# A change to a kernel

A Trainium2 kernel in Tile for eight cores. Each change is traced through the code before it is run; then its result is given, and at the end why.

## The inputs

From the reference program:

~~~python
kernel_name = 'mk_adaln_d1_jaxref_r8_0b6c38'
~~~

The reference program's inputs, by name, type and shape, before any split over the cores:

~~~text
L0_attn_x: bfloat16 [8, 512, 256]
L0_attn_W_Q: bfloat16 [16, 128, 256]
L0_attn_W_K: bfloat16 [16, 128, 256]
L0_attn_W_V: bfloat16 [16, 128, 256]
L0_attn_W_O: bfloat16 [16, 256, 128]
L0_ffn_Wg: bfloat16 [256, 8]
L0_ffn_bg: bfloat16 [8]
L0_ffn_Wgate: bfloat16 [6, 256, 128]
L0_ffn_bgate: bfloat16 [6, 128]
L0_ffn_Wup: bfloat16 [6, 256, 128]
L0_ffn_bup: bfloat16 [6, 128]
L0_ffn_Wdown: bfloat16 [6, 128, 256]
L0_ffn_bdown: bfloat16 [6, 256]
L0_ffn_Ws_up: bfloat16 [256, 256]
L0_ffn_bs_up: bfloat16 [256]
L0_ffn_Ws_down: bfloat16 [256, 256]
L0_ffn_bs_down: bfloat16 [256]
L0_c: bfloat16 [8, 256]
L0_wmod: bfloat16 [256, 1536]
~~~

## The kernel

This version passes the check below.

~~~python
import math
import concourse.bass as bass
import concourse.tile as tile
from concourse import mybir
from concourse.libnrt import ArmIdentity, get_dma_mask_from_physical
F32 = mybir.dt.float32
BF = mybir.dt.bfloat16
ACT = mybir.ActivationFunctionType
ALU = mybir.AluOpType
AX = mybir.AxisListType
POOL = mybir.EngineType.Pool
NH, DH, D, S = 16, 128, 256, 512
NT = 4
NE, H = 6, 128
SCALE = 1.0 / math.sqrt(DH)
EPS = 1e-5
def input_shard_spec():
    b = ("core_a", "core_b", "hbm")
    return {"L0_attn_x": (b, None, None), "L0_c": (b, None)}
def kernel(tc: tile.TileContext, ins: dict, outs: list) -> None:
    nc = tc.nc
    out = outs[0]
    x = ins["L0_attn_x"]
    with (
        tc.sbuf_pool(name="const", bufs=1) as cst,
        tc.sbuf_pool(name="work", bufs=3) as wk,
        tc.psum_pool(name="ps", bufs=8) as ps,
    ):
        xs = cst.tile([128, NT, D], BF, name="xs")
        rows = cst.tile([14, 128], BF, name="rows")
        wmod = cst.tile([128, 2, 6 * D], BF, name="wmod")
        wq = cst.tile([128, NH, D], BF, name="wq")
        wk_ = cst.tile([128, NH, D], BF, name="wk")
        wv = cst.tile([128, NH, D], BF, name="wv")
        wo = cst.tile([128, NH, 2, 128], BF, name="wo")
        wg = cst.tile([128, 2, 8], BF, name="wg")
        bg = cst.tile([1, 8], BF, name="bg")
        wga = cst.tile([128, 2, NE, H], BF, name="wga")
        wup = cst.tile([128, 2, NE, H], BF, name="wup")
        wsu = cst.tile([128, 2, 2 * H], BF, name="wsu")
        wdn = cst.tile([128, NE + 2, D], BF, name="wdn")
        bdn = cst.tile([8, D], BF, name="bdn")
        xr = x[0].rearrange("(t p) d -> p t d", p=128)
        cT = cst.tile([128, 2], BF, name="cT")
        nc.sync.dma_start(out=xs[:, 0:2, :], in_=xr[:, 0:2, :])
        nc.scalar.dma_start(out=xs[:, 2:4, :], in_=xr[:, 2:4, :])
        nc.scalar.dma_start(out=cT[:], in_=ins["L0_c"][0].rearrange("(k p) -> p k", p=128))
        wmr = ins["L0_wmod"].rearrange("(k p) n -> p k n", p=128)
        wqr = ins["L0_attn_W_Q"].rearrange("h e d -> e h d")
        wkr = ins["L0_attn_W_K"].rearrange("h e d -> e h d")
        wvr = ins["L0_attn_W_V"].rearrange("h e d -> e h d")
        wor = ins["L0_attn_W_O"].rearrange("h (p k) e -> p h k e", k=2)
        def load_qkv(a, b):
            nc.sync.dma_start(out=wq[:, a:b], in_=wqr[:, a:b])
            nc.sync.dma_start(out=wk_[:, a:b], in_=wkr[:, a:b])
            nc.sync.dma_start(out=wv[:, a:b], in_=wvr[:, a:b])
        nc.sync.dma_start(out=wq[:, 0:2], in_=wqr[:, 0:2])
        nc.sync.dma_start(out=wmod[:, :, 0:2 * D], in_=wmr[:, :, 0:2 * D])
        nc.sync.dma_start(out=wk_[:, 0:2], in_=wkr[:, 0:2])
        nc.sync.dma_start(out=wv[:, 0:2], in_=wvr[:, 0:2])
        load_qkv(2, 4)
        nc.sync.dma_start(out=wmod[:, :, 2 * D:], in_=wmr[:, :, 2 * D:])
        nc.sync.dma_start(out=wo[:, 0:4], in_=wor[:, 0:4])
        for a in range(4, 16, 4):
            load_qkv(a, a + 4)
            nc.sync.dma_start(out=wo[:, a:a + 4], in_=wor[:, a:a + 4])
            if a == 4:
                nc.sync.dma_start(out=rows[0:6, :], in_=ins["L0_ffn_bgate"][:, :])
                nc.sync.dma_start(out=rows[6:12, :], in_=ins["L0_ffn_bup"][:, :])
                nc.sync.dma_start(out=rows[12:14, :], in_=ins["L0_ffn_bs_up"][:].rearrange("(a b) -> a b", a=2))
        nc.sync.dma_start(out=wg[:], in_=ins["L0_ffn_Wg"].rearrange("(k p) n -> p k n", p=128))
        nc.sync.dma_start(out=bg[:], in_=ins["L0_ffn_bg"][None, :])
        for k in range(2):
            nc.sync.dma_start(out=wga[:, k], in_=ins["L0_ffn_Wgate"].rearrange("n (k p) h -> k p n h", p=128)[k])
            nc.sync.dma_start(out=wup[:, k], in_=ins["L0_ffn_Wup"].rearrange("n (k p) h -> k p n h", p=128)[k])
        nc.sync.dma_start(out=wsu[:], in_=ins["L0_ffn_Ws_up"].rearrange("(k p) n -> p k n", p=128))
        nc.sync.dma_start(out=wdn[:, 0:NE], in_=ins["L0_ffn_Wdown"].rearrange("n p d -> p n d"))
        nc.sync.dma_start(out=wdn[:, NE:], in_=ins["L0_ffn_Ws_down"].rearrange("(n p) d -> p n d", p=128))
        ident = cst.tile([128, 128], BF, name="ident")
        nc.gpsimd.memset(ident[:], 1.0)
        nc.gpsimd.affine_select(ident[:], ident[:], [[1, 128]], ALU.is_equal, 0.0, base=0, channel_multiplier=-1)
        mhalf = cst.tile([128, NT], F32, name="mhalf")
        nc.gpsimd.memset(mhalf[:], -0.5)
        nc.gpsimd.memset(bdn[:], 0.0)
        nc.sync.dma_start(out=bdn[0:6, :], in_=ins["L0_ffn_bdown"][:, :])
        nc.sync.dma_start(out=bdn[6:7, :], in_=ins["L0_ffn_bs_down"][None, :])
        ones = cst.tile([128, 128], BF, name="ones")
        nc.vector.memset(ones[:], 1.0)
        shift = cst.tile([128, 1], F32, name="shift")
        nc.vector.memset(shift[:], -18.0)
        V = cst.tile([128, NT, NH, 130], BF, name="V")
        sel = cst.tile([8, NE, 128], BF, name="sel")
        def layernorm(src, tiles, dst_bf, name):
            ln_apply(src, tiles, dst_bf, ln_stats(src, tiles, name))
        def ln_stats(src, tiles, name):
            n = len(tiles)
            st = wk.tile([128, n, 6], F32, name="st" + name, tag="st")
            mv = wk.tile([128, n, 2], F32, name="mv" + name, tag="mv")
            rs = wk.tile([128, n], F32, name="rs" + name, tag="rs")
            for i, t in enumerate(tiles):
                nc.vector.bn_stats(st[:, i, :], src[:, t, :])
                nc.vector.bn_aggr(mv[:, i, :], st[:, i, :])
            nc.vector.tensor_scalar(rs[:], mv[:, :, 1], EPS, None, ALU.add)
            nc.gpsimd.tensor_tensor(rs[:], rs[:], mhalf[:, 0:n], ALU.pow)
            return mv, rs
        def ln_apply(src, tiles, dst_bf, stats):
            mv, rs = stats
            for i, t in enumerate(tiles):
                nc.vector.tensor_scalar(dst_bf[:, i, :], src[:, t, :], mv[:, i, 0:1], rs[:, i:i + 1],
                                        ALU.subtract, ALU.mult)
        sc_e = cst.tile([128, 2], F32, name="sc_e")
        sc_r = cst.tile([128, 2], F32, name="sc_r")
        sc_f = cst.tile([128, 2], F32, name="sc_f")
        scT = cst.tile([128, 2, 3], BF, name="scT")
        mod = cst.tile([128, 12], F32, name="mod")
        diag = cst.tile([128, 4, 128], BF, name="diag")
        gb = cst.tile([128, D], BF, name="gb")
        rt = cst.tile([128, 14], F32, name="rt")
        def silu_c():
            nc.scalar.activation(sc_e[:], cT[:], ACT.Exp, scale=-1.0)
            nc.vector.tensor_scalar(sc_e[:], sc_e[:], 1.0, None, ALU.add)
            nc.vector.reciprocal(sc_r[:], sc_e[:])
            nc.vector.tensor_tensor(scT[:, :, 0], cT[:], sc_r[:], ALU.mult)
        def mod_h():
            m_ps = ps.tile([128, 4], F32, name="m_psh", tag="b")
            for j in range(4):
                for k in range(2):
                    nc.tensor.matmul(m_ps[:, j:j + 1], wmod[:, k, j * 128:(j + 1) * 128], scT[:, k, 0:1],
                                     start=(k == 0), stop=(k == 1 and j < 2))
                if j >= 2:
                    nc.tensor.matmul(m_ps[:, j:j + 1], ones[0:1, :], ones[0:1, 0:1], start=False, stop=True)
            nc.vector.tensor_copy(mod[:, 0:4], m_ps[:])
        def silu_split():
            nc.vector.tensor_tensor(sc_f[:], cT[:], sc_r[:], ALU.mult)
            for i in range(3):
                if i:
                    nc.vector.tensor_copy(scT[:, :, i], sc_f[:])
                if i < 2:
                    nc.vector.tensor_tensor(sc_f[:], sc_f[:], scT[:, :, i], ALU.subtract)
        def mod_rest():
            m_ps = ps.tile([128, 8, 3], F32, name="m_psr", tag="b")
            for j in range(4, 12):
                for k in range(2):
                    if j < 6:
                        w = wmod[:, k, 2 * D:3 * D].rearrange("a (p j) -> a j p", j=2)[:, j - 4, :]
                    else:
                        c = (j + 4 if j < 8 else j - 2) * 128
                        w = wmod[:, k, c:c + 128]
                    nc.tensor.matmul(m_ps[:, j - 4, :], w, scT[:, k, :], start=(k == 0), stop=(k == 1))
            nc.vector.tensor_reduce(mod[:, 4:12], m_ps[:], AX.X, ALU.add)
            sg = cst.tile([128, 4], F32, name="gsign")
            m = mod[:, 4:8]
            nc.vector.tensor_scalar(sg[:], m, 0.0, 2.0, ALU.is_ge, ALU.mult)
            nc.vector.tensor_scalar(sg[:], sg[:], -1.0, None, ALU.add)
            nc.vector.tensor_tensor(m, m, sg[:], ALU.mult)
            nc.vector.tensor_scalar(m, m, 0.25, None, ALU.max)
            nc.vector.tensor_tensor(m, m, sg[:], ALU.mult)
            for k in range(4):
                nc.vector.tensor_scalar(diag[:, k, :], ident[:], mod[:, 4 + k:5 + k], None, ALU.mult)
            nc.vector.tensor_scalar(mod[:, 10:12], mod[:, 10:12], 1.0, None, ALU.add)
        def gb_row():
            g_ps = ps.tile([128, D], F32, name="g_ps", tag="b")
            for k in range(2):
                nc.tensor.matmul(g_ps[:, k * 128:(k + 1) * 128], ones[:], diag[:, 2 + k, :], start=True, stop=True)
            nc.vector.tensor_copy(gb[:], g_ps[:])
            rt_ps = ps.tile([128, 14], BF, name="rt_ps", tag="b")
            nc.tensor.transpose(rt_ps[:], rows[:], ident[0:14, 0:14])
            nc.vector.tensor_copy(rt[:], rt_ps[:])
        hn = cst.tile([128, NT, D], BF, name="hn")
        hT = cst.tile([128, 2, S], BF, name="hT")
        wdg = wdn
        bdg = bdn
        def LN1_a():
            layernorm(xs, [0, 1], hn, "1a")
            layernorm(xs, [2, 3], hn[:, 2:4, :], "1b")
        def LN1_b():
            for hf in range(2):
                c = slice(hf * 256, hf * 256 + 256)
                tps = [ps.tile([128, 256], BF, name=f"tp{k}{hf}", tag="b") for k in range(2)]
                for k in range(2):
                    for i in range(2):
                        nc.tensor.transpose(tps[k][:, i * 128:(i + 1) * 128], hn[:, hf * 2 + i, k * 128:(k + 1) * 128],
                                            ident[:])
                nc.scalar.activation(hT[:, 0, c], tps[0][:], ACT.Identity, bias=mod[:, 0:1], scale=mod[:, 2:3])
                nc.vector.tensor_scalar(hT[:, 1, c], tps[1][:], mod[:, 3:4], mod[:, 1:2], ALU.mult, ALU.add)
        WT = cst.tile([128, NH, 3, 2, 128], BF, name="WT")
        WoT = cst.tile([128, NH, D], BF, name="WoT")
        QT = cst.tile([128, NH, S], BF, name="QT")
        KT = cst.tile([128, NH, S], BF, name="KT")
        zT = cst.tile([128, NH, S], BF, name="zT")
        def weights(h):
            tp = ps.tile([128, 6, 128], BF, name=f"wt{h}", tag="b")
            for m, w in enumerate((wq, wk_, wv)):
                for k in range(2):
                    nc.tensor.transpose(tp[:, m * 2 + k, :], w[:, h, k * 128:(k + 1) * 128], ident[:])
            if h < 2:
                nc.scalar.activation(WT[:, h], tp[:], ACT.Copy)
            else:
                nc.vector.tensor_copy(WT[:, h], tp[:])
        def weights_o(h):
            tp = ps.tile([128, 2, 128], F32, name=f"wot{h}", tag="b")
            for k in range(2):
                nc.tensor.matmul(tp[:, k, :], wo[:, h, k, :], diag[:, k, :], start=True, stop=True)
            nc.vector.tensor_copy(WoT[:, h, :].rearrange("e (p k) -> e k p", k=2), tp[:])
        def proj(h):
            for m, dst, eng in ((0, QT, "a"), (1, KT, "a")):
                p_ps = ps.tile([128, S], F32, name=f"qk{h}_{m}", tag="b")
                for k in range(2):
                    nc.tensor.matmul(p_ps[:], WT[:, h, m, k, :], hT[:, k, :], start=(k == 0), stop=(k == 1))
                if eng == "a":
                    nc.scalar.activation(dst[:, h, :], p_ps[:], ACT.Copy)
                else:
                    nc.vector.tensor_copy(dst[:, h, :], p_ps[:])
        def projv(h):
            for t2 in range(2):
                p_ps = ps.tile([128, 2, 2, 128], F32, name=f"v{h}_{t2}", tag="b")
                for i in range(2):
                    t = t2 * 2 + i
                    for k in range(2):
                        nc.tensor.matmul(p_ps[:, i], hT[:, k, t * 128:(t + 1) * 128], WT[:, h:h + 2, 2, k, :],
                                         start=(k == 0), stop=(k == 1))
                nc.scalar.activation(V[:, t2 * 2:t2 * 2 + 2, h:h + 2, 0:128], p_ps[:], ACT.Copy)
        rls = cst.tile([128, NH, NT], F32, name="rls")
        pts = {}
        zs = {}
        def scores(h, half):
            q0 = half * 256
            for bi, kts in enumerate([[0, 1]] if half == 0 else [[0, 1], [2, 3]]):
                n = 512 if (half == 1 and bi == 0) else 384
                s_ps = ps.tile([128, n], F32, name=f"s{h}_{half}_{bi}", tag="b")
                P = wk.tile([128, n], BF, name=f"p{h}_{half}_{bi}", tag=f"P{n}_{bi}", bufs=4)
                off = 0
                for kt in kts:
                    lo = max(q0, kt * 128)
                    w = q0 + 256 - lo
                    nc.tensor.matmul(s_ps[:, off:off + w], KT[:, h, kt * 128:(kt + 1) * 128], QT[:, h, lo:lo + w],
                                     start=True, stop=True)
                    for t in range(lo // 128, half * 2 + 2):
                        pts[(h, kt, t)] = P[:, off + t * 128 - lo:off + t * 128 - lo + 128]
                    off += w
                nc.scalar.activation(P[:], s_ps[:], ACT.Exp, bias=shift[:], scale=SCALE)
                if n == 384:
                    dg = P[:].rearrange("p (a b) -> p a b", a=3)[:, 0::2, :]
                    nc.gpsimd.affine_select(dg, dg, [[0, 2], [1, 128]], ALU.is_ge, 0.0, base=0, channel_multiplier=-1)
        def pv(h, half):
            z_ps = ps.tile([128, 2, 130], F32, name=f"z{h}_{half}", tag="b")
            for i in range(2):
                t = half * 2 + i
                for kt in range(t + 1):
                    nc.tensor.matmul(z_ps[:, i, 0:129], pts.pop((h, kt, t)), V[:, kt, h, 0:129], start=(kt == 0), stop=(kt == t))
            rl = rls[:, h, half * 2:half * 2 + 2]
            nc.vector.reciprocal(rl, z_ps[:, :, 128])
            z = wk.tile([128, 2, 128], BF, name=f"zz{h}_{half}", tag="zz", bufs=3)
            nc.vector.tensor_tensor(z[:], z_ps[:, :, 0:128], rl[:, :, None].broadcast_to([128, 2, 128]), ALU.mult)
            zs[(h, half)] = z
        def ztrans(h, half):
            t_ps = ps.tile([128, 256], BF, name=f"zt{h}_{half}", tag="b")
            z = zs.pop((h, half))
            for i in range(2):
                nc.tensor.transpose(t_ps[:, i * 128:(i + 1) * 128], z[:, i, :], ident[:])
            nc.vector.tensor_copy(zT[:, h, half * 256:half * 256 + 256], t_ps[:])
        acc = {}
        def wout(h, half):
            if h == 0:
                acc[half] = ps.tile([128, 2, D], F32, name=f"o{half}", tag="b")
            for i in range(2):
                t = half * 2 + i
                nc.tensor.matmul(acc[half][:, i, :], zT[:, h, t * 128:(t + 1) * 128], WoT[:, h, :],
                                 start=(h == 0 and i == 0), stop=(h == NH - 1), skip_group_check=True)
            if h == NH - 1:
                for i in range(2):
                    t = half * 2 + i
                    nc.vector.tensor_tensor(x2[:, t, :], acc[half][:, i, :], xs[:, t, :], ALU.add)
        x2 = cst.tile([128, NT, D], F32, name="x2")
        ws = [cst.tile([128, 2, 8], BF, name=f"w{i}") for i in range(2)]
        for i in range(2):
            nc.vector.memset(ws[i][:], 1.0)
        h2T_ = [cst.tile([128, 2, 256], BF, name=f"h2T{i}") for i in range(2)]
        hid_ = [cst.tile([128, NE + 2, 256], BF, name=f"hid{i}") for i in range(2)]
        wT_ = [cst.tile([8, 256], BF, name=f"wT{i}") for i in range(2)]
        st2, h2Ts, wTs = {}, {}, {}
        def ln2_stats(half):
            st2[half] = ln_stats(x2, [half * 2, half * 2 + 1], f"2{half}")
            h2Ts[half] = h2T_[half]
        def ln2_norm(half):
            hn2 = wk.tile([128, 2, D], BF, name=f"hn2_{half}", tag="hn2", bufs=2)
            ln_apply(x2, [half * 2, half * 2 + 1], hn2, st2[half])
            st2[half] = hn2, h2T_[half]
        def ln2_a(half):
            ln2_stats(half)
            ln2_norm(half)
        def ln2_b(half):
            hn2, h2T = st2[half]
            for k in range(2):
                tp = ps.tile([128, 2, 256], BF, name=f"tp2{half}_{k}", tag="b")
                for i in range(2):
                    nc.tensor.transpose(tp[:, k, i * 128:(i + 1) * 128], hn2[:, i, k * 128:(k + 1) * 128], ident[:])
                if k == 0:
                    nc.scalar.activation(h2T[:, k, :], tp[:, k, :], ACT.Identity, bias=mod[:, 8:9], scale=mod[:, 10:11])
                else:
                    nc.vector.tensor_scalar(h2T[:, k, :], tp[:, k, :], mod[:, 11:12], mod[:, 9:10], ALU.mult, ALU.add)
        def router_a(half):
            h2T = h2Ts[half]
            gt_ps = ps.tile([128, 2, 8], F32, name=f"gt{half}", tag="b")
            for i in range(2):
                for k in range(2):
                    nc.tensor.matmul(gt_ps[:, i, :], h2T[:, k, i * 128:(i + 1) * 128], wg[:, k, :],
                                     start=(k == 0), stop=False)
                nc.tensor.matmul(gt_ps[:, i, :], ones[0:1, :], bg[:], start=False, stop=True)
            gl = wk.tile([128, 2, 8], F32, name=f"gl{half}", tag="gl")
            srt = wk.tile([128, 2, 8], F32, name=f"srt{half}", tag="srt")
            msk = wk.tile([128, 2, 8], F32, name=f"msk{half}", tag="msk")
            sm = wk.tile([128, 2], F32, name=f"sm{half}", tag="sm")
            for i in range(2):
                nc.vector.max(srt[:, i, :], gt_ps[:, i, :])
            nc.vector.tensor_tensor(gl[:], gt_ps[:], srt[:, :, 0:1].broadcast_to([128, 2, 8]), ALU.subtract)
            nc.scalar.activation(gl[:], gl[:], ACT.Tanh, scale=0.5)
            nc.vector.tensor_tensor(msk[:], gt_ps[:], srt[:, :, 5:6].broadcast_to([128, 2, 8]), ALU.is_ge)
            st2[half] = gl, msk, sm
        def router_c(half):
            gl, msk, sm = st2[half]
            nc.vector.scalar_tensor_tensor(msk[:], gl[:], 1.0, msk[:], ALU.add, ALU.mult)
            nc.vector.tensor_scalar(gl[:], gl[:], -1.0, 1.0, ALU.mult, ALU.add)
            nc.vector.reciprocal(gl[:], gl[:])
            nc.vector.tensor_tensor(gl[:], msk[:], gl[:], ALU.mult)
            nc.vector.tensor_reduce(sm[:], gl[:], AX.X, ALU.add)
            nc.vector.reciprocal(sm[:], sm[:])
            nc.vector.tensor_tensor(ws[half][:, :, 0:6], gl[:, :, 0:6], sm[:, :, None].broadcast_to([128, 2, 6]), ALU.mult)
        def router_b(half):
            w = ws[half]
            w_ps = ps.tile([8, 256], BF, name=f"wps{half}", tag="b")
            for i in range(2):
                nc.tensor.transpose(w_ps[:, i * 128:(i + 1) * 128], w[:, i, :], ident[:])
            wT = wT_[half]
            nc.vector.tensor_copy(wT[:], w_ps[:])
            wTs[half] = wT
        y = hn
        fst = {}
        def ffn_gu(half, n, later=None):
            if n == 0:
                fst[half] = hid_[half]
            hid, h2T = fst[half], h2Ts[half]
            gu = ps.tile([128, 2, 256], F32, name=f"gu{half}_{n}", tag="b")
            if n < NE:
                for j, w in enumerate((wga, wup)):
                    for k in range(2):
                        nc.tensor.matmul(gu[:, j], w[:, k, n, :], h2T[:, k, :], start=(k == 0), stop=(k == 1))
                sg = wk.tile([128, 256], BF, name=f"sg{half}_{n}", tag="sg")
                nc.scalar.activation(sg[:], gu[:, 0], ACT.Silu, bias=rt[:, n:n + 1])
                def product():
                    nc.vector.scalar_tensor_tensor(hid[:, n, :], gu[:, 1], rt[:, 6 + n:7 + n], sg[:], ALU.add, ALU.mult)
                if later is None:
                    product()
                else:
                    later.append(product)
            else:
                for j in range(2):
                    for k in range(2):
                        nc.tensor.matmul(gu[:, j], wsu[:, k, j * 128:(j + 1) * 128], h2T[:, k, :],
                                         start=(k == 0), stop=(k == 1))
                for j in range(2):
                    nc.scalar.activation(hid[:, NE + j, :], gu[:, j], ACT.Silu, bias=rt[:, 12 + j:13 + j])
        def ffn_w(half, n):
            wb = ps.tile([128, 2, 256], F32, name=f"wb{half}_{n}", tag="b")
            for j in range(2):
                nc.tensor.matmul(wb[:, j], sel[:, n + j, :], wTs[half][:], start=True, stop=True)
            wbs = wk.tile([128, 2, 256], BF, name=f"wbs{half}_{n}", tag="wbs", bufs=3)
            nc.scalar.activation(wbs[:], wb[:], ACT.Copy)
            h = fst[half][:, n:n + 2, :]
            nc.vector.tensor_tensor(h, h, wbs[:], ALU.mult)
        def ffn_down(half, i):
            hid, wT = fst[half], wTs[half]
            y_ps = ps.tile([128, D], F32, name=f"y{half}_{i}", tag="b")
            order = [NE, NE + 1] + list(range(NE))
            for n in order:
                nc.tensor.matmul(y_ps[:], hid[:, n, i * 128:(i + 1) * 128], wdg[:, n, :], start=(n == NE), stop=False)
            nc.tensor.matmul(y_ps[:], wT[:, i * 128:(i + 1) * 128], bdg[:], start=False, stop=True)
            nc.vector.tensor_tensor(y[:, half * 2 + i, :], y_ps[:], x2[:, half * 2 + i, :], ALU.add)
        def row_check():
            ok = wk.tile([128, 2, NH * NT], BF, name="ok", tag="ok", bufs=1)
            r = rls[:].rearrange("p a b -> p (a b)")
            nc.gpsimd.tensor_scalar(ok[:, 0], r, 1e-22, None, ALU.is_ge)
            nc.gpsimd.tensor_scalar(ok[:, 1], r, 1e22, None, ALU.is_le)
            return ok
        def row_total(ok):
            c_ps = ps.tile([1, 2 * NH * NT], F32, name="c_ps", tag="b")
            nc.tensor.matmul(c_ps[:], ones[:, 0:1], ok[:].rearrange("p a b -> p (a b)"), start=True, stop=True)
            flag = cst.tile([1, 1], mybir.dt.int32, name="flag")
            with nc.allow_low_precision("an exact integer count"):
                nc.vector.tensor_reduce(flag[:], c_ps[:], AX.X, ALU.add)
            return flag
        def safe_attention():
            with tc.For_i(0, NH) as h:
                hs = bass.ds(h, 1)
                for t in range(NT):
                    n = (t + 1) * 128
                    s_ps = ps.tile([128, n], F32, name=f"fs{t}", tag="b")
                    nc.tensor.matmul(s_ps[:], QT[:, hs, t * 128:n], KT[:, hs, 0:n], start=True, stop=True)
                    sm = x2[:, t % 2 * 2:t % 2 * 2 + 2, :].rearrange("p a b -> p (a b)")
                    nc.scalar.activation(sm[:, 0:n], s_ps[:], ACT.Copy, scale=SCALE)
                    nc.gpsimd.affine_select(sm[:, n - 128:n], sm[:, n - 128:n], [[-1, 128]], ALU.is_ge, -1e9, base=0,
                                            channel_multiplier=1)
                    mx = wk.tile([128, 2], F32, name=f"fmx{t}", tag="fmx", bufs=1)
                    nc.vector.tensor_reduce(mx[:, 0:1], sm[:, 0:n], AX.X, ALU.max)
                    nc.vector.tensor_scalar(sm[:, 0:n], sm[:, 0:n], mx[:, 0:1], None, ALU.subtract)
                    nc.scalar.activation(sm[:, 0:n], sm[:, 0:n], ACT.Exp, accum_out=mx[:, 1:2])
                    nc.vector.reciprocal(mx[:, 1:2], mx[:, 1:2])
                    P = wk.tile([128, S], BF, name=f"fp{t}", tag="P512_0", bufs=4)
                    nc.vector.tensor_scalar(P[:, 0:n], sm[:, 0:n], mx[:, 1:2], None, ALU.mult)
                    t_ps = ps.tile([128, n], BF, name=f"ft{t}", tag="b")
                    for kt in range(t + 1):
                        nc.tensor.transpose(t_ps[:, kt * 128:(kt + 1) * 128], P[:, kt * 128:(kt + 1) * 128], ident[:])
                    PT = wk.tile([128, S], BF, name=f"fpt{t}", tag="P512_0", bufs=4)
                    nc.vector.tensor_copy(PT[:, 0:n], t_ps[:])
                    z_ps = ps.tile([128, 128], F32, name=f"fz{t}", tag="b")
                    for kt in range(t + 1):
                        nc.tensor.matmul(z_ps[:], V[:, kt, hs, 0:128], PT[:, kt * 128:(kt + 1) * 128],
                                         start=(kt == 0), stop=(kt == t))
                    nc.vector.tensor_copy(zT[:, hs, t * 128:n], z_ps[:])
        def redo():
            safe_attention()
            for half in range(2):
                for h in range(NH):
                    wout(h, half)
                ln2_a(half)
                ln2_b(half)
                if half == 0:
                    router_a(0)
                    router_c(0)
                    router_b(0)
                    for n in range(NE + 1):
                        ffn_gu(0, n)
                    for n in range(0, NE, 2):
                        ffn_w(0, n)
        def prep_ffn(n):
            if n < NE + 2:
                nc.gpsimd.tensor_tensor(wdg[:, n], wdn[:, n], gb[:], ALU.mult)
            else:
                nc.gpsimd.tensor_tensor(bdg[:], bdn[:], gb[0:8, :], ALU.mult)
        gath = cst.tile([128, 7, NT, D], BF, name="gath")
        def warm(name, n, cols=256):
            d_ps = ps.tile([128, cols], F32, name="warm" + name, tag="b")
            for i in range(n):
                nc.tensor.matmul(d_ps[:].rearrange("p (a b) -> p a b", b=128), ones[:],
                                 ones[:, None, :].broadcast_to([128, cols // 128, 128]), start=True, stop=True)
        def at(f, h, *a):
            if 0 <= h < NH:
                f(h, *a)
        nc.gpsimd.memset(V[:, :, 0:2, 128:130], 1.0)
        with tc.manual_schedule(engines={mybir.EngineType.PE, POOL}):
            silu_c()
            LN1_a()
            warm("a", 21)
            weights(0)
            weights(1)
            mod_h()
            warm("b", 4)
            LN1_b()
            nc.gpsimd.memset(V[:, :, 2:NH, 128:130], 1.0)
            warm("d", 4)
            proj(0)
            projv(0)
            silu_split()
            weights(2)
            proj(1)
            mod_rest()
            for h in range(NH + 5):
                at(weights, h + 3)
                at(weights_o, h - 2)
                at(scores, h, 0)
                if h % 2 == 1:
                    at(projv, h + 1)
                at(pv, h - 1, 0)
                at(proj, h + 2)
                at(ztrans, h - 2, 0)
                at(wout, h - 4, 0)
                if h == 1:
                    nc.gpsimd.memset(sel[:], 1.0)
                if h == 2:
                    nc.gpsimd.affine_select(sel[:], sel[:], [[1, NE], [0, 128]], ALU.is_equal, 0.0, base=0,
                                            channel_multiplier=-1)
                if h == 5:
                    gb_row()
                if 8 <= h < 17:
                    prep_ffn(h - 8)
                if h >= NH:
                    at(scores, h - NH, 1)
                    at(pv, h - NH - 2, 1)
                    at(ztrans, h - NH - 3, 1)
            ln2_a(0)
            for h in range(5, NH + 1):
                at(scores, h, 1)
                at(pv, h - 2, 1)
                at(ztrans, h - 3, 1)
                at(wout, h - 5, 1)
                if h == 9:
                    ln2_b(0)
                if h == 11:
                    router_a(0)
                    router_c(0)
                if h == 14:
                    router_b(0)
        with tc.manual_schedule(engines={mybir.EngineType.PE, POOL, mybir.EngineType.DVE, mybir.EngineType.Activation}):
            ffn_gu(0, 0)
            wout(12, 1)
            pv(15, 1)
            ztrans(14, 1)
            ffn_gu(0, 1)
            wout(13, 1)
            ztrans(15, 1)
            ok = row_check()
            wout(14, 1)
            ffn_gu(0, 2)
            wout(15, 1)
            ffn_w(0, 0)
            ln2_stats(1)
            ffn_gu(0, 3)
            ffn_w(0, 2)
            ffn_gu(0, 4)
            ln2_norm(1)
            ffn_gu(0, 5)
            flag = row_total(ok)
            ffn_gu(0, 6)
            warm("c", 8)
            ln2_b(1)
            ffn_w(0, 4)
            warm("e", 4)
        total = nc.values_load(flag[0:1, 0:1], min_val=0, max_val=256 * NH * NT,
                               skip_runtime_bounds_check_because="two tests of 128 * NH * NT rows")
        with tc.If(total != 256 * NH * NT, preferred_fallthrough_block=False):
            redo()
        with tc.manual_schedule(engines={mybir.EngineType.PE, POOL, mybir.EngineType.DVE, mybir.EngineType.Activation}):
            ffn_gu(1, 0)
            router_a(1)
            ffn_down(0, 0)
            ffn_gu(1, 1)
            ffn_gu(1, 2)
            router_c(1)
            ffn_gu(1, 3)
            ffn_gu(1, 4)
            router_b(1)
            ffn_gu(1, 5)
            ffn_w(1, 0)
            ffn_w(1, 2)
            ffn_down(0, 1)
            ffn_gu(1, 6)
            ffn_w(1, 4)
            for i in range(2):
                ffn_down(1, i)
        arms = [ArmIdentity(k, n=128) for k in range(128)]
        by_logical = {a.logical: a.pa for a in arms}
        pieces = [(0, 1), (1, 2), (2, 3), (3, 4)]
        with tc.collective(replica_groups=[list(range(8))], shared_outs=[gath[:]], sems=len(pieces)) as cc:
            for arm in tc.SwitchCoreId([POOL, mybir.EngineType.SP], n=128):
                r = arm.logical % 8
                base = arm.logical - r
                dst = by_logical[base]
                for (t0, t1), recv in zip(pieces, cc.sems):
                    if r == 0:
                        inc = sum(bin(get_dma_mask_from_physical(by_logical[base + k].phys, dst.phys)).count("1")
                                  for k in range(1, 8))
                        cc.wait_entry_barrier(synchronizes=[gath[:, :, t0:t1, :]])
                        cc.wait_inc(recv, inc, acquire=[gath[:, :, t0:t1, :]])
                        nc.sync.dma_start(out=out[0, t0 * 128:t1 * 128].rearrange("(t p) d -> p t d", p=128),
                                          in_=y[:, t0:t1, :])
                        for t in range(t0, t1):
                            nc.sync.dma_start(out=out[1:8, t * 128:(t + 1) * 128].rearrange("r p d -> p r d"),
                                              in_=gath[:, :, t, :])
                    else:
                        cc.remote_dma(gath[:, r - 1, t0:t1, :], y[:, t0:t1, :], remote_sem=recv, pid=dst.pnc,
                                      routing_id=dst.rid,
                                      dma_engine_mask=get_dma_mask_from_physical(arm.pa.phys, dst.phys))
~~~

## The check

Each version is built for the chip and then run in the instruction-level simulator with its race detector on. The run must end, and the outputs must be finite and agree with the reference within bounds. A version can fail by a data race, a semaphore race, a deadlock, NaN or inf, wrong values, a read of memory that it has not written, or a refusal by the build. The simulator fills memory that was never written with NaN and refuses most reads of bytes that still belong to an earlier tile. Tile gives a tile its slot at its first write; tiles of one tag take their slots in the order in which the code first writes them, while other ready work may be reordered; a deadlock over slots is found when the kernel is built.

## Change 1, to the kernel above

~~~diff
--- before.py
+++ after.py
@@ -11,6 +11,7 @@
 POOL = mybir.EngineType.Pool
 NH, DH, D, S = 16, 128, 256, 512
 NT = 4
+TS = ((0, 1, 2), (3,))
 NE, H = 6, 128
 SCALE = 1.0 / math.sqrt(DH)
 EPS = 1e-5
@@ -224,98 +225,109 @@
         pts = {}
         zs = {}
         def scores(h, half):
-            q0 = half * 256
-            for bi, kts in enumerate([[0, 1]] if half == 0 else [[0, 1], [2, 3]]):
-                n = 512 if (half == 1 and bi == 0) else 384
+            q0, q1 = TS[half][0] * 128, TS[half][-1] * 128 + 128
+            for bi, kts in enumerate(((0,), (1, 2)) if half == 0 else ((0, 1, 2, 3),)):
+                n = sum(q1 - max(q0, kt * 128) for kt in kts)
                 s_ps = ps.tile([128, n], F32, name=f"s{h}_{half}_{bi}", tag="b")
                 P = wk.tile([128, n], BF, name=f"p{h}_{half}_{bi}", tag=f"P{n}_{bi}", bufs=4)
-                off = 0
+                off, dg = 0, []
                 for kt in kts:
                     lo = max(q0, kt * 128)
-                    w = q0 + 256 - lo
+                    w = q1 - lo
                     nc.tensor.matmul(s_ps[:, off:off + w], KT[:, h, kt * 128:(kt + 1) * 128], QT[:, h, lo:lo + w],
                                      start=True, stop=True)
-                    for t in range(lo // 128, half * 2 + 2):
+                    for t in range(lo // 128, q1 // 128):
                         pts[(h, kt, t)] = P[:, off + t * 128 - lo:off + t * 128 - lo + 128]
+                    if lo == kt * 128:
+                        dg.append(off // 128)
                     off += w
                 nc.scalar.activation(P[:], s_ps[:], ACT.Exp, bias=shift[:], scale=SCALE)
-                if n == 384:
-                    dg = P[:].rearrange("p (a b) -> p a b", a=3)[:, 0::2, :]
-                    nc.gpsimd.affine_select(dg, dg, [[0, 2], [1, 128]], ALU.is_ge, 0.0, base=0, channel_multiplier=-1)
+                d = P[:].rearrange("p (a b) -> p a b", b=128)[:, dg[0]:dg[-1] + 1:max(1, dg[-1] - dg[0]), :]
+                nc.gpsimd.affine_select(d, d, [[0, len(dg)], [1, 128]], ALU.is_ge, 0.0, base=0, channel_multiplier=-1)
+        def group(h, half):
+            if half == 0:
+                return [(h, t) for t in TS[0]], rls[:, h, 0:3], zT[:, h, 0:384]
+            return [(h, 3), (h + 1, 3)], rls[:, h:h + 2, 3], zT[:, h:h + 2, 384:512]
         def pv(h, half):
-            z_ps = ps.tile([128, 2, 130], F32, name=f"z{h}_{half}", tag="b")
-            for i in range(2):
-                t = half * 2 + i
+            items, rl, _ = group(h, half)
+            n = len(items)
+            z_ps = ps.tile([128, n, 130], F32, name=f"z{h}_{half}", tag="b")
+            for i, (g, t) in enumerate(items):
                 for kt in range(t + 1):
-                    nc.tensor.matmul(z_ps[:, i, 0:129], pts.pop((h, kt, t)), V[:, kt, h, 0:129], start=(kt == 0), stop=(kt == t))
-            rl = rls[:, h, half * 2:half * 2 + 2]
+                    nc.tensor.matmul(z_ps[:, i, 0:129], pts.pop((g, kt, t)), V[:, kt, g, 0:129], start=(kt == 0),
+                                     stop=(kt == t))
             nc.vector.reciprocal(rl, z_ps[:, :, 128])
-            z = wk.tile([128, 2, 128], BF, name=f"zz{h}_{half}", tag="zz", bufs=3)
-            nc.vector.tensor_tensor(z[:], z_ps[:, :, 0:128], rl[:, :, None].broadcast_to([128, 2, 128]), ALU.mult)
+            z = wk.tile([128, n, 128], BF, name=f"zz{h}_{half}", tag=f"zz{half}", bufs=3)
+            nc.vector.tensor_tensor(z[:], z_ps[:, :, 0:128], rl[:, :, None].broadcast_to([128, n, 128]), ALU.mult)
             zs[(h, half)] = z
         def ztrans(h, half):
-            t_ps = ps.tile([128, 256], BF, name=f"zt{h}_{half}", tag="b")
+            items, _, dst = group(h, half)
+            n = len(items)
+            t_ps = ps.tile([128, n, 128], BF, name=f"zt{h}_{half}", tag="b")
             z = zs.pop((h, half))
-            for i in range(2):
-                nc.tensor.transpose(t_ps[:, i * 128:(i + 1) * 128], z[:, i, :], ident[:])
-            nc.vector.tensor_copy(zT[:, h, half * 256:half * 256 + 256], t_ps[:])
+            for i in range(n):
+                nc.tensor.transpose(t_ps[:, i, :], z[:, i, :], ident[:])
+            nc.vector.tensor_copy(dst.rearrange("p (a b) -> p a b", b=128) if half == 0 else dst, t_ps[:])
         acc = {}
         def wout(h, half):
             if h == 0:
-                acc[half] = ps.tile([128, 2, D], F32, name=f"o{half}", tag="b")
-            for i in range(2):
-                t = half * 2 + i
-                nc.tensor.matmul(acc[half][:, i, :], zT[:, h, t * 128:(t + 1) * 128], WoT[:, h, :],
-                                 start=(h == 0 and i == 0), stop=(h == NH - 1), skip_group_check=True)
+                for t in TS[half][0::2]:
+                    n = min(2, TS[half][-1] + 1 - t)
+                    a = ps.tile([128, n, D], F32, name=f"o{t}", tag="b")
+                    for i in range(n):
+                        acc[t + i] = a[:, i, :], i == 0
+            for t in TS[half]:
+                a, first = acc[t]
+                nc.tensor.matmul(a, zT[:, h, t * 128:(t + 1) * 128], WoT[:, h, :],
+                                 start=(h == 0 and first), stop=(h == NH - 1), skip_group_check=True)
             if h == NH - 1:
-                for i in range(2):
-                    t = half * 2 + i
-                    nc.vector.tensor_tensor(x2[:, t, :], acc[half][:, i, :], xs[:, t, :], ALU.add)
+                for t in TS[half]:
+                    nc.vector.tensor_tensor(x2[:, t, :], acc[t][0], xs[:, t, :], ALU.add)
         x2 = cst.tile([128, NT, D], F32, name="x2")
-        ws = [cst.tile([128, 2, 8], BF, name=f"w{i}") for i in range(2)]
+        TN = [len(t) for t in TS]
+        ws = [cst.tile([128, TN[i], 8], BF, name=f"w{i}") for i in range(2)]
         for i in range(2):
             nc.vector.memset(ws[i][:], 1.0)
-        h2T_ = [cst.tile([128, 2, 256], BF, name=f"h2T{i}") for i in range(2)]
-        hid_ = [cst.tile([128, NE + 2, 256], BF, name=f"hid{i}") for i in range(2)]
-        wT_ = [cst.tile([8, 256], BF, name=f"wT{i}") for i in range(2)]
-        st2, h2Ts, wTs = {}, {}, {}
+        h2T_ = [cst.tile([128, 2, TN[i] * 128], BF, name=f"h2T{i}") for i in range(2)]
+        hid_ = [cst.tile([128, NE + 2, TN[i] * 128], BF, name=f"hid{i}") for i in range(2)]
+        wT_ = [cst.tile([8, TN[i] * 128], BF, name=f"wT{i}") for i in range(2)]
+        st2 = {}
         def ln2_stats(half):
-            st2[half] = ln_stats(x2, [half * 2, half * 2 + 1], f"2{half}")
-            h2Ts[half] = h2T_[half]
+            st2[half] = ln_stats(x2, TS[half], f"2{half}")
         def ln2_norm(half):
-            hn2 = wk.tile([128, 2, D], BF, name=f"hn2_{half}", tag="hn2", bufs=2)
-            ln_apply(x2, [half * 2, half * 2 + 1], hn2, st2[half])
-            st2[half] = hn2, h2T_[half]
+            hn2 = wk.tile([128, TN[half], D], BF, name=f"hn2_{half}", tag=f"hn2{half}", bufs=1)
+            ln_apply(x2, TS[half], hn2, st2[half])
+            st2[half] = hn2
         def ln2_a(half):
             ln2_stats(half)
             ln2_norm(half)
         def ln2_b(half):
-            hn2, h2T = st2[half]
+            hn2, h2T = st2[half], h2T_[half]
+            tps = []
             for k in range(2):
-                tp = ps.tile([128, 2, 256], BF, name=f"tp2{half}_{k}", tag="b")
-                for i in range(2):
-                    nc.tensor.transpose(tp[:, k, i * 128:(i + 1) * 128], hn2[:, i, k * 128:(k + 1) * 128], ident[:])
-                if k == 0:
-                    nc.scalar.activation(h2T[:, k, :], tp[:, k, :], ACT.Identity, bias=mod[:, 8:9], scale=mod[:, 10:11])
-                else:
-                    nc.vector.tensor_scalar(h2T[:, k, :], tp[:, k, :], mod[:, 11:12], mod[:, 9:10], ALU.mult, ALU.add)
+                tp = ps.tile([128, TN[half] * 128], BF, name=f"tp2{half}_{k}", tag="b")
+                tps.append(tp)
+                for i in range(TN[half]):
+                    nc.tensor.transpose(tp[:, i * 128:(i + 1) * 128], hn2[:, i, k * 128:(k + 1) * 128], ident[:])
+            nc.scalar.activation(h2T[:, 0, :], tps[0][:], ACT.Identity, bias=mod[:, 8:9], scale=mod[:, 10:11])
+            nc.vector.tensor_scalar(h2T[:, 1, :], tps[1][:], mod[:, 11:12], mod[:, 9:10], ALU.mult, ALU.add)
         def router_a(half):
-            h2T = h2Ts[half]
-            gt_ps = ps.tile([128, 2, 8], F32, name=f"gt{half}", tag="b")
-            for i in range(2):
+            h2T, n = h2T_[half], TN[half]
+            gt_ps = ps.tile([128, n, 8], F32, name=f"gt{half}", tag="b")
+            for i in range(n):
                 for k in range(2):
                     nc.tensor.matmul(gt_ps[:, i, :], h2T[:, k, i * 128:(i + 1) * 128], wg[:, k, :],
                                      start=(k == 0), stop=False)
                 nc.tensor.matmul(gt_ps[:, i, :], ones[0:1, :], bg[:], start=False, stop=True)
-            gl = wk.tile([128, 2, 8], F32, name=f"gl{half}", tag="gl")
-            srt = wk.tile([128, 2, 8], F32, name=f"srt{half}", tag="srt")
-            msk = wk.tile([128, 2, 8], F32, name=f"msk{half}", tag="msk")
-            sm = wk.tile([128, 2], F32, name=f"sm{half}", tag="sm")
-            for i in range(2):
+            gl = wk.tile([128, n, 8], F32, name=f"gl{half}", tag=f"gl{half}", bufs=1)
+            srt = wk.tile([128, n, 8], F32, name=f"srt{half}", tag=f"srt{half}", bufs=1)
+            msk = wk.tile([128, n, 8], F32, name=f"msk{half}", tag=f"msk{half}", bufs=1)
+            sm = wk.tile([128, n], F32, name=f"sm{half}", tag=f"sm{half}", bufs=1)
+            for i in range(n):
                 nc.vector.max(srt[:, i, :], gt_ps[:, i, :])
-            nc.vector.tensor_tensor(gl[:], gt_ps[:], srt[:, :, 0:1].broadcast_to([128, 2, 8]), ALU.subtract)
+            nc.vector.tensor_tensor(gl[:], gt_ps[:], srt[:, :, 0:1].broadcast_to([128, n, 8]), ALU.subtract)
             nc.scalar.activation(gl[:], gl[:], ACT.Tanh, scale=0.5)
-            nc.vector.tensor_tensor(msk[:], gt_ps[:], srt[:, :, 5:6].broadcast_to([128, 2, 8]), ALU.is_ge)
+            nc.vector.tensor_tensor(msk[:], gt_ps[:], srt[:, :, 5:6].broadcast_to([128, n, 8]), ALU.is_ge)
             st2[half] = gl, msk, sm
         def router_c(half):
             gl, msk, sm = st2[half]
@@ -325,57 +337,49 @@
             nc.vector.tensor_tensor(gl[:], msk[:], gl[:], ALU.mult)
             nc.vector.tensor_reduce(sm[:], gl[:], AX.X, ALU.add)
             nc.vector.reciprocal(sm[:], sm[:])
-            nc.vector.tensor_tensor(ws[half][:, :, 0:6], gl[:, :, 0:6], sm[:, :, None].broadcast_to([128, 2, 6]), ALU.mult)
+            nc.vector.tensor_tensor(ws[half][:, :, 0:6], gl[:, :, 0:6],
+                                    sm[:, :, None].broadcast_to([128, TN[half], 6]), ALU.mult)
         def router_b(half):
-            w = ws[half]
-            w_ps = ps.tile([8, 256], BF, name=f"wps{half}", tag="b")
-            for i in range(2):
-                nc.tensor.transpose(w_ps[:, i * 128:(i + 1) * 128], w[:, i, :], ident[:])
-            wT = wT_[half]
-            nc.vector.tensor_copy(wT[:], w_ps[:])
-            wTs[half] = wT
+            w_ps = ps.tile([8, TN[half] * 128], BF, name=f"wps{half}", tag="b")
+            for i in range(TN[half]):
+                nc.tensor.transpose(w_ps[:, i * 128:(i + 1) * 128], ws[half][:, i, :], ident[:])
+            nc.vector.tensor_copy(wT_[half][:], w_ps[:])
         y = hn
-        fst = {}
-        def ffn_gu(half, n, later=None):
-            if n == 0:
-                fst[half] = hid_[half]
-            hid, h2T = fst[half], h2Ts[half]
-            gu = ps.tile([128, 2, 256], F32, name=f"gu{half}_{n}", tag="b")
+        def ffn_gu(half, n):
+            hid, h2T, N = hid_[half], h2T_[half], TN[half] * 128
+            if half == 0:
+                gu = [ps.tile([128, N], F32, name=f"gu{half}_{n}_{j}", tag="b")[:] for j in range(2)]
+            else:
+                t = ps.tile([128, 2, N], F32, name=f"gu{half}_{n}", tag="b")
+                gu = [t[:, 0], t[:, 1]]
+            for j in range(2):
+                for k in range(2):
+                    w = (wga, wup)[j][:, k, n, :] if n < NE else wsu[:, k, j * 128:(j + 1) * 128]
+                    nc.tensor.matmul(gu[j], w, h2T[:, k, :], start=(k == 0), stop=(k == 1))
             if n < NE:
-                for j, w in enumerate((wga, wup)):
-                    for k in range(2):
-                        nc.tensor.matmul(gu[:, j], w[:, k, n, :], h2T[:, k, :], start=(k == 0), stop=(k == 1))
-                sg = wk.tile([128, 256], BF, name=f"sg{half}_{n}", tag="sg")
-                nc.scalar.activation(sg[:], gu[:, 0], ACT.Silu, bias=rt[:, n:n + 1])
-                def product():
-                    nc.vector.scalar_tensor_tensor(hid[:, n, :], gu[:, 1], rt[:, 6 + n:7 + n], sg[:], ALU.add, ALU.mult)
-                if later is None:
-                    product()
-                else:
-                    later.append(product)
+                sg = wk.tile([128, N], BF, name=f"sg{half}_{n}", tag=f"sg{half}", bufs=2)
+                nc.scalar.activation(sg[:], gu[0], ACT.Silu, bias=rt[:, n:n + 1])
+                nc.vector.scalar_tensor_tensor(hid[:, n, :], gu[1], rt[:, 6 + n:7 + n], sg[:], ALU.add, ALU.mult)
             else:
                 for j in range(2):
-                    for k in range(2):
-                        nc.tensor.matmul(gu[:, j], wsu[:, k, j * 128:(j + 1) * 128], h2T[:, k, :],
-                                         start=(k == 0), stop=(k == 1))
-                for j in range(2):
-                    nc.scalar.activation(hid[:, NE + j, :], gu[:, j], ACT.Silu, bias=rt[:, 12 + j:13 + j])
+                    nc.scalar.activation(hid[:, NE + j, :], gu[j], ACT.Silu, bias=rt[:, 12 + j:13 + j])
         def ffn_w(half, n):
-            wb = ps.tile([128, 2, 256], F32, name=f"wb{half}_{n}", tag="b")
-            for j in range(2):
-                nc.tensor.matmul(wb[:, j], sel[:, n + j, :], wTs[half][:], start=True, stop=True)
-            wbs = wk.tile([128, 2, 256], BF, name=f"wbs{half}_{n}", tag="wbs", bufs=3)
+            m, N = (1, 3)[half], TN[half] * 128
+            wb = ps.tile([128, m, N], F32, name=f"wb{half}_{n}", tag="b")
+            for j in range(m):
+                nc.tensor.matmul(wb[:, j], sel[:, n + j, :], wT_[half][:], start=True, stop=True)
+            wbs = wk.tile([128, m, N], BF, name=f"wbs{half}_{n}", tag="wbs", bufs=3)
             nc.scalar.activation(wbs[:], wb[:], ACT.Copy)
-            h = fst[half][:, n:n + 2, :]
+            h = hid_[half][:, n:n + m, :]
             nc.vector.tensor_tensor(h, h, wbs[:], ALU.mult)
         def ffn_down(half, i):
-            hid, wT = fst[half], wTs[half]
+            hid, wT, t = hid_[half], wT_[half], TS[half][i]
             y_ps = ps.tile([128, D], F32, name=f"y{half}_{i}", tag="b")
             order = [NE, NE + 1] + list(range(NE))
             for n in order:
                 nc.tensor.matmul(y_ps[:], hid[:, n, i * 128:(i + 1) * 128], wdg[:, n, :], start=(n == NE), stop=False)
             nc.tensor.matmul(y_ps[:], wT[:, i * 128:(i + 1) * 128], bdg[:], start=False, stop=True)
-            nc.vector.tensor_tensor(y[:, half * 2 + i, :], y_ps[:], x2[:, half * 2 + i, :], ALU.add)
+            nc.vector.tensor_tensor(y[:, t, :], y_ps[:], x2[:, t, :], ALU.add)
         def row_check():
             ok = wk.tile([128, 2, NH * NT], BF, name="ok", tag="ok", bufs=1)
             r = rls[:].rearrange("p a b -> p (a b)")
@@ -430,7 +434,7 @@
                     router_b(0)
                     for n in range(NE + 1):
                         ffn_gu(0, n)
-                    for n in range(0, NE, 2):
+                    for n in range(NE):
                         ffn_w(0, n)
         def prep_ffn(n):
             if n < NE + 2:
@@ -483,48 +487,59 @@
                     gb_row()
                 if 8 <= h < 17:
                     prep_ffn(h - 8)
-                if h >= NH:
-                    at(scores, h - NH, 1)
-                    at(pv, h - NH - 2, 1)
-                    at(ztrans, h - NH - 3, 1)
+                if h >= NH and h % 2 == 0:
+                    scores(h - NH, 1)
+                    scores(h - NH + 1, 1)
+                    if h - NH >= 2:
+                        pv(h - NH - 2, 1)
+                    if h - NH >= 4:
+                        ztrans(h - NH - 4, 1)
             ln2_a(0)
-            for h in range(5, NH + 1):
-                at(scores, h, 1)
-                at(pv, h - 2, 1)
-                at(ztrans, h - 3, 1)
-                at(wout, h - 5, 1)
-                if h == 9:
+            for h in range(6, NH, 2):
+                scores(h, 1)
+                scores(h + 1, 1)
+                pv(h - 2, 1)
+                ztrans(h - 4, 1)
+                if h >= 8:
+                    wout(h - 8, 1)
+                    wout(h - 7, 1)
+                if h == 8:
                     ln2_b(0)
-                if h == 11:
+                if h == 10:
                     router_a(0)
                     router_c(0)
                 if h == 14:
                     router_b(0)
         with tc.manual_schedule(engines={mybir.EngineType.PE, POOL, mybir.EngineType.DVE, mybir.EngineType.Activation}):
+            wout(8, 1)
+            wout(9, 1)
+            ztrans(12, 1)
             ffn_gu(0, 0)
+            pv(14, 1)
+            wout(10, 1)
+            wout(11, 1)
+            ok = row_check()
+            ffn_gu(0, 1)
+            ztrans(14, 1)
             wout(12, 1)
-            pv(15, 1)
-            ztrans(14, 1)
-            ffn_gu(0, 1)
             wout(13, 1)
-            ztrans(15, 1)
-            ok = row_check()
+            ffn_w(0, 0)
+            ffn_gu(0, 2)
             wout(14, 1)
-            ffn_gu(0, 2)
             wout(15, 1)
-            ffn_w(0, 0)
             ln2_stats(1)
+            ffn_w(0, 1)
             ffn_gu(0, 3)
             ffn_w(0, 2)
+            ln2_norm(1)
             ffn_gu(0, 4)
-            ln2_norm(1)
+            flag = row_total(ok)
+            ffn_w(0, 3)
+            ln2_b(1)
             ffn_gu(0, 5)
-            flag = row_total(ok)
+            ffn_w(0, 4)
             ffn_gu(0, 6)
-            warm("c", 8)
-            ln2_b(1)
-            ffn_w(0, 4)
-            warm("e", 4)
+            ffn_w(0, 5)
         total = nc.values_load(flag[0:1, 0:1], min_val=0, max_val=256 * NH * NT,
                                skip_runtime_bounds_check_because="two tests of 128 * NH * NT rows")
         with tc.If(total != 256 * NH * NT, preferred_fallthrough_block=False):
@@ -532,21 +547,20 @@
         with tc.manual_schedule(engines={mybir.EngineType.PE, POOL, mybir.EngineType.DVE, mybir.EngineType.Activation}):
             ffn_gu(1, 0)
             router_a(1)
+            ffn_gu(1, 1)
+            router_c(1)
+            ffn_gu(1, 2)
             ffn_down(0, 0)
-            ffn_gu(1, 1)
-            ffn_gu(1, 2)
-            router_c(1)
             ffn_gu(1, 3)
             ffn_gu(1, 4)
+            ffn_gu(1, 5)
+            ffn_gu(1, 6)
+            ffn_down(0, 1)
             router_b(1)
-            ffn_gu(1, 5)
             ffn_w(1, 0)
-            ffn_w(1, 2)
-            ffn_down(0, 1)
-            ffn_gu(1, 6)
-            ffn_w(1, 4)
-            for i in range(2):
-                ffn_down(1, i)
+            ffn_w(1, 3)
+            ffn_down(0, 2)
+            ffn_down(1, 0)
         arms = [ArmIdentity(k, n=128) for k in range(128)]
         by_logical = {a.logical: a.pa for a in arms}
         pieces = [(0, 1), (1, 2), (2, 3), (3, 4)]
~~~

### Trace

1. Hunks in order.
   - `TS = ((0,1,2),(3,))` replaces the two equal halves.
   - `scores`: two s/P tiles for half 0, one for half 1; tags P384_0, P384_1, P512_0; a mask block list `dg`.
   - `group`, `pv`, `ztrans`: three tiles of one head, or tile 3 of two heads; tags zz0, zz1; slices of rls and zT.
   - `wout`: accumulators o0, o2, o3.
   - ws, h2T_, hid_, wT_ are resized by `TN`; the dicts h2Ts, wTs, fst go.
   - ln2 and router: tags hn2{half}, gl/srt/msk/sm{half}, bufs=1.
   - `ffn_gu`: two PSUM tiles for half 0; `ffn_w`: one expert or three.
   - `redo`, the main loop, the block before the If and the block after it are reordered.

2. `scores`, half 0: q0=0, q1=384. For bi=0, kts (0,): n=384, lo=0, dg=[0], and the slice `[0:1:1]` is one block. For bi=1, kts (1,2): widths 256 and 128, n=384, offsets 0 and 256, dg=[0,2], slice `0:3:2`, two blocks. Half 1: four widths of 128, n=512; only kt=3 meets `lo == kt * 128`, at off 384, so dg=[3], slice `3:4:1`. Is a causal block left unmasked? Diagonals (0,0), (1,1), (2,2), (3,3) are all selected, and the other blocks have kt<t. The keys in `pts` are kt=0 with t=0..2, kt=1 with t=1,2, kt=2 with t=2, then kt=0..3 with t=3: ten, as `pv` pops. The PSUM tiles take 1536 and 2048 bytes, one bank each.

3. `pv`, half 0: z_ps is 3*130*4=1560 bytes. Each later group starts with `start=(kt == 0)`, which clears the bits of the whole bank. The Trainium skill's PSUM page says that bits are cleared and data is not, and the earlier group in that bank has finished, so its sums stand. Half 1 writes `rls[:, h:h+2, 3]` from `z_ps[:, :, 128]`, [128,2] both. Over h=0,2,..,14 that fills t=3 of every head, and half 0 fills t=0..2, so `row_check` reads 64 written columns.

4. `ztrans`: half 0 views zT[:, h, 0:384] as [128,3,128]; half 1 has zT[:, h:h+2, 384:512], [128,2,128]. Both match t_ps, whose 768 and 512 bytes fit a bank.

5. `wout`: `TS[0][0::2]` is (0,2), giving o0 with n=2 and o2 with n=1; half 1 gives o3 alone. At h=0, t=0 starts o0, t=1 does not start, t=2 starts its own bank. Could t=1 add to old data? The start of t=0 cleared the bits of that bank, so the first write of t=1 overwrites, as the PSUM page describes. Two banks are held until head 15 instead of one. In the loop the other tiles are each evacuated by the function that writes them, so six banks remain for PE in code order, and no tile needs a seventh live.

6. Order of half 1. The loop ends at h=20: h=16 writes scores 0,1; h=18 scores 2,3 and pv 0; h=20 scores 4,5, pv 2, ztrans 0. Next h=6: scores 6,7, pv 4, ztrans 2. Do the four P512_0 slots suffice? At scores 6 the live heads are 4 and 5; with 6 and 7 there are four, and pv 4 frees two before scores 8. At h=8: ztrans 4, wout 0,1, whose zT came from ztrans 0. At h=14: scores 14,15, pv 12, ztrans 10, wout 6,7. The block then runs wout 8,9 (ztrans 8 came at h=12), ztrans 12, pv 14, wout 10,11, ztrans 14, wout 12..15. Each head is summed once, after its transpose. zz1 has at most two or three tiles live.

7. `row_check` stands after `pv(14, 1)`, the last writer of rls. `ln2_stats(1)` follows wout 15, which writes x2 tile 3.

8. FFN, half 0: each gu tile is 384*4=1536 bytes, two banks per call, read at once by Silu and the product. `sg0` has two slots. `ffn_w` with m=1 is called for 0..5, each after its `ffn_gu`; with m=3 it is called at 0 and 3 for half 1, after gu 0..5 and `router_b(1)`. wb is 1536 bytes in both cases. `redo` runs `for n in range(NE)`, matching m=1. Do removed names survive? `h2Ts`, `wTs`, `fst` and `later` have no remaining use in the functions changed, and no other printed function names them.

9. `st2`: `ln2_norm` stores hn2 and `ln2_b` reads it; `router_a` then stores the triple for `router_c`. In `redo` the same order repeats for half 0, and half 1 ends with hn2 before `router_a(1)` replaces it. The bufs=1 tags are written again in `redo` only after the earlier readers, so no slot cycle arises. `ws` columns 6 and 7 keep the memset ones.

10. SBUF, with tiles rounded to 32 bytes. const: weights, inputs and biases through bdn 53056; cT, ident, mhalf, ones and shift 608; V and sel 18176; small tiles, diag and gb 1824; hn, hT 4096; WT 24576; WoT 8192; QT, KT, zT 49152; rls 256; x2 4096; ws 96; h2T 2048; hid 8192; wT 1024; flag 32; gath 14336: 189760. work: st, mv, rs 480; P 10240; zz 2304+1536; hn2 2048; router 448; sg 2048; wbs 2304; ok 256; fmx 32: 21696. Total 211456. The Trainium skill's SBUF page gives 224 KiB less 16 KiB of scratch, about 208 KiB, or 212992: 1536 bytes spare. The margin is thin, and the figure is approximate.

11. After the If: `ffn_down(0,0..2)` and `(1,0)` write y tiles 0,1,2,3 through `TS[half][i]`; `ffn_gu(1,6)` and both `ffn_w(1,·)` precede `ffn_down(1,0)`. The y read by the collective is fully written. The PSUM operands stay off GpSimd: its new `affine_select` takes P in SBUF.

12. Weighing: shapes, bits, slots and order all close. The riskiest new access is t=1 in o0 without a start, closed by `acc[t + i] = a[:, i, :], i == 0` with t=0 issued first. What remains open is the 1536-byte SBUF margin. The forecast is a pass.

Verdict before the run: it passes the check (chance of passing: 83 in 100).

### Result

The version passed the check.

## Why change 1 passed

A near version read memory that it had not written, or went out of bounds:

~~~text
concourse.bass_interp.WorkerFailure: Worker process crashed during simulation: 1 (exit code 1), 2 (exit code 1), 3 (exit code 1), 4 (exit code 1), 5 (exit code 1), 6 (exit code 1), 7 (exit code 1), 8 (exit code 1)
Worker 1 raised RuntimeError: Attempt to read data for sbuf tensor zT_182 (id: 41) accessed memory that's uninitialized
(The other workers' errors are in this exception's `raised`, and on stderr.)
~~~

From that version to this one:

~~~diff
--- before.py
+++ after.py
@@ -493,4 +493,6 @@
                     if h - NH >= 2:
                         pv(h - NH - 2, 1)
+                    if h - NH >= 4:
+                        ztrans(h - NH - 4, 1)
             ln2_a(0)
             for h in range(6, NH, 2):
~~~

The place most easily broken is the changeover of half 1 between two loops. Heads now go in pairs and the transposes trail the scores by four heads, so the first trip of `for h in range(6, NH, 2)` has `ztrans(2, 1)` as its transpose. Pair 0 must therefore be transposed before it, in the tail of the main loop.

There, h=16 runs scores 0 and 1, h=18 runs `pv(0, 1)`, and h=20 runs scores 4 and 5, `pv(2, 1)` and, through `if h - NH >= 4: ztrans(h - NH - 4, 1)`, `ztrans(0, 1)`. That call writes `zT[:, 0:2, 384:512]`. `wout(0, 1)` and `wout(1, 1)` read those columns at h=8 of the second loop.

The near version lacks exactly these two lines. No other call there transposes pair 0, so the columns are never written; its run stops with "sbuf tensor zT_182" and "accessed memory that's uninitialized". The message names the tensor, not the reader: likely `wout(0, 1)`, the first reader of those columns.

The rule comes from the code and the message: an unwritten region may as a rule not be read by a matmul such as the one in `wout`. The old kernel covered the head with `at(ztrans, h - NH - 3, 1)` and the second loop's `at(ztrans, h - 3, 1)`.

On a chip. No chip run of this version is shown, and a pass in the simulator leaves that open.

The trace in hindsight. Step 6 decided it: "h=20 scores 4,5, pv 2, ztrans 0" is the call missing from the near version, and its follow-up "whose zT came from ztrans 0" names the reader.

One loose count in step 6: "at most two or three tiles live" for zz1. Recounted, it is two: `pv(h - 2, 1)` adds one before `ztrans(h - 4, 1)` frees the older.

The other numbers recount correctly, including step 10: 189760 + 21696 = 211456, 1536 below 212992. The pass settles that doubt for the build. Step 12 ranked the start-less t=1 write in `o0` as riskiest; the near run shows that the order in step 6 was the place that broke. Nor is that write new, as step 12 says: the old `start=(h == 0 and i == 0)` already left t=1 of half 0 without a start. Step 1 lists `redo` as reordered, but there only the `ffn_w` loop changed, from `range(0, NE, 2)` to `range(NE)`.

To carry over. When a software-pipelined stage changes its stride or lag across two loops, list every index that each stage gets from both loops, and check that the first index of each late stage is issued before its first reader.
